# A change to a kernel

A Trainium2 kernel in Tile for eight cores. Each change is traced through the code before it is run; then its result is given, and at the end why.

## The inputs

From the reference program:

~~~python
kernel_name = 'mk_seq_preln_d1_jaxref_r4_206d28'
~~~

The reference program's inputs, by name, type and shape, before any split over the cores:

~~~text
L0_attn_x: bfloat16 [8, 1024, 256]
L0_attn_Wqkv: bfloat16 [256, 768]
L0_attn_Wo: bfloat16 [256, 256]
L0_attn_bo: bfloat16 [256]
L0_ffn_cn_w1: bfloat16 [256, 256]
L0_ffn_cn_b1: bfloat16 [256]
L0_ffn_cn_w2: bfloat16 [256, 128]
L0_ffn_cn_b2: bfloat16 [128]
L0_ffn_cn_w3: bfloat16 [128, 64]
L0_ffn_cn_b3: bfloat16 [64]
L0_ffn_cn_w4: bfloat16 [64, 1]
L0_ffn_cn_b4: bfloat16 [1]
L0_ffn_gc_w1: bfloat16 [256, 128]
L0_ffn_gc_b1: bfloat16 [128]
L0_ffn_gc_w2: bfloat16 [128, 64]
L0_ffn_gc_b2: bfloat16 [64]
L0_ffn_gc_w3: bfloat16 [64, 1]
L0_ffn_gc_b3: bfloat16 [1]
L0_ffn_adaptive_range: bfloat16 [1]
~~~

## The kernel

This version passes the check below. Parts that the changes do not touch are left out, as marked.

~~~python
from contextlib import ExitStack
import ml_dtypes
import numpy as np
from concourse import bass, mybir
from concourse.libnrt import get_dma_mask_from_physical, logical_to_physical_core_id, PhysicalAddress
BF = mybir.dt.bfloat16
F32 = mybir.dt.float32
ACT = mybir.ActivationFunctionType
ALU = mybir.AluOpType
T, C, H, D = 1024, 256, 16, 16
G = 4
EPS = 1e-5
def input_shard_spec():
    return {"L0_attn_x": (("core_a", "core_b", "hbm"), None, None)}
def _constants():
    half = D // 2
    inv = 1.0 / 10000.0 ** (np.arange(half, dtype=np.float64) / half)
    ang = np.arange(T, dtype=np.float64)[None, :] * inv[:, None]
    cos = np.repeat(np.cos(ang), 2, axis=0)
    sin = np.repeat(np.sin(ang), 2, axis=0)
    sin[0::2] *= -1.0
    trig = np.tile(np.concatenate([cos, sin], axis=0), (4, 1))
    bf = ml_dtypes.bfloat16
    return trig.astype(bf), np.eye(128).astype(bf)
def kernel(tc, ins, outs):
# ... lines 26 to 30 left out
    I = {k.replace("L0_", ""): v for k, v in ins.items()}
    with (
        tc.sbuf_pool(name="const", bufs=1) as cp,
        tc.sbuf_pool(name="work", bufs=3) as wp,
        tc.psum_pool(name="ps", bufs=1) as pp,
        ExitStack() as stack,
    ):
        sp = stack.enter_context(tc.psum_pool(name="scores", bufs=3))
        nc.scalar.preload_act_table_set("natural_log_exp_and_others")
        xv = I["attn_x"][0].rearrange("(t p) c -> p t c", p=128)
        x = cp.tile([128, 8, C], BF, name="x")
        nc.sync.dma_start(out=x[:, 0:4, :], in_=xv[:, 0:4, :])
        wqkv = cp.tile([128, 2, 768], BF, name="wqkv")
        nc.scalar.dma_start(out=wqkv[:], in_=I["attn_Wqkv"][:, :].rearrange("(k p) n -> p k n", p=128))
        eye = cp.tile([128, 128], BF, name="eye")
        nc.sync.dma_start(out=eye[:], in_=eye_d[:, :])
        trig = cp.tile([128, T], BF, name="trig")
        nc.scalar.dma_start(out=trig[:], in_=trig_d[:, :])
        nc.sync.dma_start(out=x[:, 4:8, :], in_=xv[:, 4:8, :])
        def load(key, shape, view):
            t = cp.tile(shape, BF, name="w_" + key)
            nc.sync.dma_start(out=t[:], in_=view)
            return t
# ... lines 54 to 57 left out
        w4 = cp.tile([128, 2], BF, name="w4")
        nc.gpsimd.memset(w4[:], 0.0)
        b3 = cp.tile([128, 1], BF, name="b3")
        for j in range(2):
# ... lines 62 to 64 left out
            )
        b1 = load("b1", [128, 2], I["ffn_cn_b1"][:].rearrange("(k p) -> p k", p=128))
        b2 = load("b2", [128, 1], I["ffn_cn_b2"][:].rearrange("(p o) -> p o", o=1))
        b4 = load("b4", [128, 1], I["ffn_cn_b4"][:].partition_broadcast(128))
# ... lines 69 to 76 left out
        wq = cp.tile([128, 2, H, 32], BF, name="wq")
        wk = cp.tile([128, 2, H, 32], BF, name="wk")
        V = cp.tile([128, 8, H, 32], BF, name="V")
        xn = cp.tile([128, 8, C], BF, name="xn")
        xnT = cp.tile([128, 2, T], BF, name="xnT")
        Qa = cp.tile([128, G, T], BF, name="Qa")
        Ka = cp.tile([128, G, T], BF, name="Ka")
        Kr = cp.tile([128, G, T], BF, name="Kr")
        On = cp.tile([128, 8, C], BF, name="On")
        recs = cp.tile([128, 8, H], F32, name="recs")
        OT = cp.tile([128, 2, T], BF, name="OT")
        xb = cp.tile([128, 8, C], F32, name="xb")
        x1 = cp.tile([128, 8, C], F32, name="x1")
        x0 = cp.tile([128, 8, C], BF, name="x0")
        x0T = cp.tile([128, 2, T], BF, name="x0T")
        j0 = cp.tile([128, 8, C], BF, name="j0")
        n0 = cp.tile([128, 8, C], BF, name="n0")
        AB = cp.tile([128, 8, 2 * C], BF, name="AB")
        warm = cp.tile([128, 512], BF, name="warm")
        one = cp.tile([128, 1], BF, name="one")
        nc.gpsimd.memset(one[:], 1.0)
        ones = cp.tile([128, 1], BF, name="ones")
        nc.gpsimd.memset(ones[:], 1.0 / T)
        eps = cp.tile([128, 1], F32, name="eps")
        nc.gpsimd.memset(eps[:], EPS)
        tri = cp.tile([128, 2, 128], BF, name="tri")
        nc.gpsimd.memset(tri[:], 1.0)
        nc.gpsimd.affine_select(
            tri[:], tri[:], pattern=[[0, 2], [1, 128]], compare_op=ALU.is_ge, fill=0.0, base=0, channel_multiplier=-1
        )
        vcopy = nc.vector.tensor_copy
        def ln_stats(src, t0, n):
            mv = wp.tile([128, n, 2], F32, name="bnmv", bufs=3)
            for i in range(n):
                st = wp.tile([128, 6], F32, name="bnst", bufs=3)
                nc.vector.bn_stats(st[:], src[:, t0 + i, :])
                nc.vector.bn_aggr(mv[:, i, :], st[:])
            return mv
        def ln_apply(src, dst, t0, n, mv):
            r = wp.tile([128, n], F32, name="rstd", bufs=3)
            nc.scalar.activation(r[:], mv[:, :, 1], ACT.Ln, bias=eps[:])
            nc.scalar.activation(r[:], r[:], ACT.Exp, scale=-0.5)
            for i in range(n):
                nc.vector.tensor_scalar(
                    dst[:, t0 + i, :], src[:, t0 + i, :], mv[:, i, 0:1], r[:, i : i + 1], ALU.subtract, ALU.mult
                )
        misc_from = [(pp, "misc", 1)]
        I32 = mybir.dt.int32
        def newton_steps(src, dst, t0, n, mean, sq):
            u = wp.tile([128, n], F32, name="nv", bufs=3)
            nc.vector.tensor_scalar(u[:], sq, 0.5 / C, 0.5 * EPS, ALU.mult, ALU.add)
            yield
            y = wp.tile([128, n], F32, name="ny", bufs=3)
            nc.vector.tensor_scalar(y[:].bitcast(I32), u[:].bitcast(I32), 1, None, ALU.logical_shift_right)
            yield
            nc.vector.tensor_scalar(y[:].bitcast(I32), y[:].bitcast(I32), -1, 0x5F3759DF - (1 << 22), ALU.mult, ALU.add)
            yield
            t = wp.tile([128, n], F32, name="nt", bufs=3)
            for _ in range(2):
                nc.vector.tensor_tensor(t[:], y[:], y[:], ALU.mult)
                yield
                nc.vector.tensor_tensor(t[:], t[:], u[:], ALU.mult)
                yield
                nc.vector.scalar_tensor_tensor(y[:], t[:], 1.5, y[:], ALU.subtract, ALU.mult)
                yield
            for i in range(n):
                nc.vector.tensor_scalar(
                    dst[:, t0 + i, :], src[:, t0 + i, :], mean[:, i : i + 1], y[:, i : i + 1],
                    ALU.subtract, ALU.mult,
                )
                yield
        def ln_newton(src, dst, t0, n, mv):
            u = wp.tile([128, n], F32, name="nv", bufs=3)
            nc.vector.tensor_scalar(u[:], mv[:, :, 1], EPS, 0.5, ALU.add, ALU.mult)
            y = wp.tile([128, n], F32, name="ny", bufs=3)
            nc.vector.tensor_scalar(y[:].bitcast(I32), u[:].bitcast(I32), 1, None, ALU.logical_shift_right)
            nc.vector.tensor_scalar(y[:].bitcast(I32), y[:].bitcast(I32), -1, 0x5F3759DF - (1 << 22), ALU.mult, ALU.add)
            t = wp.tile([128, n], F32, name="nt", bufs=3)
            for _ in range(2):
# ... lines 156 to 162 left out
        def misc(shape, dt, name):
            pool, tag, bufs = misc_from[0]
            return pool.tile(shape, dt, name=name, tag=tag, bufs=bufs)
        def transposes(src, dstT, t0, n, eng):
            ps = misc([128, 2, n, 128], BF, "tp")
            for i in range(n):
                for k in range(2):
                    nc.tensor.transpose(ps[:, k, i, :], src[:, t0 + i, k * 128 : (k + 1) * 128], eye[:])
            eng(dstT[:, :, t0 * 128 : (t0 + n) * 128], ps[:].rearrange("p k a b -> p k (a b)"))
        def project(w, dst, g, qt, ps):
            sl = slice(qt * 512, (qt + 1) * 512)
            for k in range(2):
                nc.tensor.matmul(
                    ps, w[:, k, 4 * g : 4 * g + 4, :].rearrange("p h d -> p (h d)"), xnT[:, k, sl],
                    start=(k == 0), stop=(k == 1),
                )
            nc.vector.tensor_tensor(dst[:, g, sl], ps, trig[:, sl], ALU.mult)
        swap = [i ^ 16 for i in range(32)]
        def rotate_k(g, c0, w):
            ks = wp.tile([128, 512], BF, name="ks", bufs=2)
            nc.vector.stream_shuffle(ks[:, 0:w], Ka[:, g, c0 : c0 + w], mask=swap)
            nc.vector.tensor_tensor(Kr[:, g, c0 : c0 + w], Ka[:, g, c0 : c0 + w], ks[:, 0:w], ALU.add)
        def project_k(g, qt, ps):
            project(wk, Ka, g, qt, ps)
            rotate_k(g, qt * 512, 512)
        def values(t, n, ps, eng):
            for j in range(n):
                for k in range(2):
                    nc.tensor.matmul(
                        ps[:, j, :], xnT[:, k, (t + j) * 128 : (t + j + 1) * 128], wqkv[:, k, 512:768],
                        start=(k == 0), stop=(k == 1),
                    )
            eng(V[:, t : t + n, :, 0:16], ps.rearrange("p j (h d) -> p j h d", d=16))
        def f_q(g, qt):
            return lambda: project(wq, Qa, g, qt, misc([128, 512], F32, "qp")[:])
        def f_k(g, qt):
            return lambda: project_k(g, qt, misc([128, 512], F32, "kp")[:])
        def f_v(t):
            return lambda: values(t, 2, misc([128, 2, C], F32, "vp")[:], vcopy)
        def units(qt):
            d = 4 * qt
            u = [[(kb, 0, 512, 0)] for kb in range(d)]
            return u + [[(d, 0, 512, 0)], [(d + 1, 128, 384, 0), (d + 3, 384, 128, 384)], [(d + 2, 256, 256, 0)]]
# ... lines 206 to 208 left out
        def scores(s, pair):
            g, qt, unit, _ = steps[s]
            S = sp.tile([128, 2, 512], F32, name="S", tag="S", bufs=3)
            P = wp.tile([128, 2, 512], BF, name="P", bufs=8)
# ... lines 213 to 222 left out
            width = sum(u[2] for u in unit)
            nc.scalar.activation(P[:, :, 0:width], S[:, :, 0:width], ACT.Exp, scale=D**-0.5)
            for kb, c0, w, off in unit:
                if kb >= 4 * qt and s >= len(steps) - 2:
# ... lines 227 to 234 left out
        def weighted(s):
            g, qt, unit, i = steps[s]
            if i == 0:
                Os[g, qt] = pp.tile([128, 512], F32, name="O", tag="O", bufs=1)
            O = Os[g, qt]
            n = len(units(qt))
            for kb, c0, w, off in unit:
                for pair in range(2):
                    P = Ps[s, pair]
# ... lines 244 to 251 left out
        def normalize(g, t, osb, n, parts=False):
            steps = normalized(g, t, osb, n)
            if parts:
                return steps
            for _ in steps:
                pass
# ... lines 258 to 265 left out
            nc.vector.reciprocal(rec, ps[:, :, :, 16:17])
            yield
            nc.vector.tensor_tensor(
                On[:, t : t + n, 64 * g : 64 * g + 64].rearrange("p t (h d) -> p t h d", d=16),
                ps[:, :, :, 0:16], rec.to_broadcast([128, n, 4, 16]), ALU.mult,
            )
            yield
        def flip(k, t, n, eng):
            ps = misc([128, n, 128], BF, "flip")
            for i in range(n):
                nc.tensor.transpose(ps[:, i, :], On[:, t + i, k * 128 : (k + 1) * 128], eye[:])
            eng(OT[:, k, t * 128 : (t + n) * 128], ps[:].rearrange("p a b -> p (a b)"))
        def finish_group(g, qt):
            osbs[g, qt] = wp.tile([128, 512], BF, name="osb", bufs=2)
            vcopy(osbs[g, qt][:], Os[g, qt][:])
        def out_proj(t, ks, dst):
            ps = misc([128, 2, C], F32, "yp")
            for j in range(2):
                for k in ks:
                    nc.tensor.matmul(
                        ps[:, j, :], OT[:, k, (t + j) * 128 : (t + j + 1) * 128], wo[:, k, :],
                        start=(k == ks[0]), stop=(k == ks[-1]),
                    )
            nc.vector.tensor_tensor(dst[:, t : t + 2, :], ps[:], xb[:, t : t + 2, :], ALU.add)
        def twist(t):
            q = [x0[:, t : t + 2, 64 * m : 64 * m + 64] for m in range(4)]
            z = [j0[:, t : t + 2, 64 * m : 64 * m + 64] for m in range(4)]
            nc.gpsimd.tensor_copy(z[0], q[2])
            nc.gpsimd.tensor_scalar(z[1], q[3], -1.0, None, ALU.mult)
            nc.gpsimd.tensor_scalar(z[2], q[0], -1.0, None, ALU.mult)
            nc.gpsimd.tensor_copy(z[3], q[1])
            nc.vector.tensor_scalar(n0[:, t : t + 2, :], x0[:, t : t + 2, :], -1.0, None, ALU.mult)
        def f_ab(t, eng):
            def go():
                ps = misc([128, 2 * C], F32, "abp")
                for k in range(2):
                    nc.tensor.matmul(
                        ps[:], x0T[:, k, t * 128 : (t + 1) * 128], wAB[:, k, :], start=(k == 0), stop=(k == 1)
                    )
                eng(AB[:, t, :], ps[:])
            return go
        gpart = cp.tile([128, 2], F32, name="gs0")
        gm = cp.tile([128, 2], BF, name="gmean")
        th0 = cp.tile([128, 4], F32, name="th0")
        def gsum(t0):
            ps = misc([128, 2], F32, "gm")
            for t in range(t0, t0 + 4):
                for k in range(2):
                    nc.tensor.matmul(
                        ps[:, k : k + 1], x0[:, t, k * 128 : (k + 1) * 128], ones[:],
                        start=(t == t0 and k == 0), stop=(t == t0 + 3), skip_group_check=True,
                    )
            if t0:
                nc.vector.tensor_tensor(gm[:], ps[:], gpart[:], ALU.add)
            else:
                nc.vector.tensor_copy(gpart[:], ps[:])
        mvs = {}
        def first_half():
            def stats(t):
                out_proj(t, [0, 1], x1)
                mvs[t] = ln_stats(x1, t, 2)
            def apply(t):
                ln_apply(x1, x0, t, 2, mvs[t])
                twist(t)
            return stats, apply
        for dst, off, copy in ((wk, 256, nc.gpsimd.tensor_copy), (wq, 0, nc.gpsimd.tensor_copy)):
            src = wqkv[:, :, off : off + 256]
            for k in range(2):
                copy(dst[:, k, :, 0:16], src[:, k, :].rearrange("p (h d) -> p h d", d=16))
                s5 = src[:, k, :].rearrange("p (h i two) -> p h i two", i=8, two=2)
                d5 = dst[:, k, :, 16:32].rearrange("p h (i two) -> p h i two", two=2)
                copy(d5[:, :, :, 0], s5[:, :, :, 1])
                copy(d5[:, :, :, 1], s5[:, :, :, 0])
        nc.gpsimd.memset(V[:, :, :, 16:32], 1.0)
        def s_half():
            return sp.tile([128, 2, 512], F32, name="kq0", tag="S", bufs=3)[:, 0, :]
        def rstd(mv, n):
            r = wp.tile([128, n], F32, name="rstd", bufs=3)
            nc.scalar.activation(r[:], mv[:, :, 1], ACT.Ln, bias=eps[:])
            nc.scalar.activation(r[:], r[:], ACT.Exp, scale=-0.5)
            return r
        def shift(mv, r, n):
            nb = wp.tile([128, n], F32, name="nmean", bufs=3)
            nc.vector.scalar_tensor_tensor(nb[:], mv[:, :, 0], -1.0, r[:], ALU.mult, ALU.mult)
            return nb
        def apply_act(t, nb, r, i):
            nc.scalar.activation(
                xn[:, t, :], x[:, t, :], ACT.Identity, bias=nb[:, i : i + 1], scale=r[:, i : i + 1]
            )
        def apply_dve(t, mv, r, i):
            nc.vector.tensor_scalar(
                xn[:, t, :], x[:, t, :], mv[:, i, 0:1], r[:, i : i + 1], ALU.subtract, ALU.mult
            )
        def stats_into(mv, i, t):
            st = wp.tile([128, 6], F32, name="bnst", bufs=3)
            nc.vector.bn_stats(st[:], x[:, t, :])
            nc.vector.bn_aggr(mv[:, i, :], st[:])
        def flip_xn(t, n, dsts):
            for i in range(n):
                for k in range(2):
                    nc.tensor.transpose(dsts[k][:, i * 128 : (i + 1) * 128], xn[:, t + i, k * 128 : (k + 1) * 128], eye[:])
        def s_bf(name):
            return sp.tile([128, 2, 512], BF, name=name, tag="S", bufs=3)
        def start():
# ... lines 370 to 373 left out
            mv = [wp.tile([128, 2, 2], F32, name=f"mv{i}", bufs=1) for i in range(4)]
# ... lines 375 to 387 left out
            stats_into(mv[2], 0, 4)
            nc.scalar.copy(xnT[:, 0, 0:512], ta[:])
            vcopy(xnT[:, 1, 0:512], tb)
            stats_into(mv[2], 1, 5)
            r2 = rstd(mv[2], 2)
# ... lines 393 to 408 left out
            project(wq, Qa, 1, 0, pp.tile([128, 512], F32, name="q10", tag="O", bufs=1)[:])
# ... lines 410 to 415 left out
            values(0, 2, pp.tile([128, 2, C], F32, name="v0", tag="O", bufs=1)[:], vcopy)
            scores(2, 1)
            r3 = rstd(mv[3], 2)
            values(2, 2, misc([128, 2, C], F32, "v2")[:], vcopy)
            scores(3, 0)
            scores(3, 1)
            for i in range(2):
                apply_dve(6 + i, mv[3], r3, i)
        sgn = cp.tile([128, 1], F32, name="sgn")
        nc.gpsimd.memset(sgn[0:64, :], 1.0)
        nc.gpsimd.memset(sgn[64:128, :], -1.0)
        wAB = cp.tile([128, 2, 2 * C], BF, name="wAB")
        for k in range(2):
            nc.gpsimd.tensor_copy(wAB[:, k, 0:C], w1[:, k, :])
        nc.gpsimd.tensor_scalar(wAB[:, 0, C:], w1[:, 1, :], sgn[:], -1.0, ALU.mult, ALU.mult)
        nc.gpsimd.tensor_scalar(wAB[:, 1, C:], w1[:, 0, :], sgn[:], None, ALU.mult)
        g3r = cp.tile([64, 128], BF, name="g3r")
        nc.gpsimd.tensor_copy(g3r[:], g3[:].to_broadcast([64, 128]))
        b4h = cp.tile([128, 1], F32, name="b4h")
        nc.gpsimd.tensor_scalar(b4h[:], b4[:], 0.5, None, ALU.mult)
        gb3h = cp.tile([128, 1], F32, name="gb3h")
        nc.gpsimd.tensor_scalar(gb3h[:], gb3[:], 0.5, None, ALU.mult)
        c3 = cp.tile([128, 1], F32, name="c3")
        nc.gpsimd.tensor_scalar(c3[:], ar[:], 0.3, None, ALU.mult)
        c7 = cp.tile([128, 1], F32, name="c7")
        nc.gpsimd.tensor_scalar(c7[:], ar[:], 0.7, None, ALU.mult)
        mine = cp.tile([128, 8, C], BF, name="mine")
        cA = cp.tile([128, 1], F32, name="cA")
        def global_net():
# ... lines 445 to 449 left out
            gh1 = wp.tile([128, 1], BF, name="gh1s")
            nc.scalar.activation(gh1[:], ps[:], ACT.Gelu, bias=gb1[:])
            yield "PE", 0.03, 0.0
            ps = misc([64, 1], F32, "gh2")
            nc.tensor.matmul(ps[:], g2[:], gh1[:], start=True, stop=True)
            yield "ACT", 0.15, 0.0
            gh2 = wp.tile([64, 1], BF, name="gh2s")
            nc.scalar.activation(gh2[:], ps[:], ACT.Gelu, bias=gb2[:])
            yield "PE", 0.03, 0.0
            ps = misc([128, 1], F32, "gh3")
            nc.tensor.matmul(ps[:], g3r[:], gh2[:], start=True, stop=True)
            yield "ACT", 0.15, 0.0
            thg = wp.tile([128, 1], F32, name="thg")
            nc.scalar.activation(thg[:], ps[:], ACT.Tanh, bias=gb3h[:], scale=0.5)
            yield "DVE", 0.15, 0.0
            nc.vector.tensor_scalar(cA[:], thg[:], c7[:], 0.1, ALU.mult, ALU.add)
        HOP = 0.2
        chunks = [(0, 4), (4, 2), (6, 2)]
        def net(c, cyc):
            t0, n = chunks[c]
            w, half = 128 * n, 64 * n
            h1 = wp.tile([128, 2, 512], BF, name="h1", bufs=4)
            p1 = (0.11 if cyc else 0.11) * n
            yield "PE", (2 if cyc else 0.5) * p1, 0.16 * n if cyc else 0.0
            h1p = []
            for m in range(2):
                ps = fp.tile([128, 512], F32, name="h1p", tag="f", bufs=6)
                h1p.append(ps)
                if cyc == 0:
                    for k in range(2):
                        if (m, k) != (0, 0):
                            yield "PE", 0.5 * p1, HOP
                        nc.tensor.matmul(
                            ps[:, 0:w], w1[:, k, m * 128 : (m + 1) * 128], x0T[:, k, t0 * 128 : t0 * 128 + w],
                            start=(k == 0), stop=(k == 1),
                        )
                else:
                    for i in range(n):
                        for q, d in enumerate(state[c, "diag"][i]):
                            nc.tensor.matmul(
                                ps[:, i * 128 : (i + 1) * 128],
                                AB[:, t0 + i, q * C + m * 128 : q * C + (m + 1) * 128], d,
                                start=(q == 0), stop=(q == 1), skip_group_check=True,
                            )
            yield "ACT", 0.3 + 0.22 * n, p1
            for m in range(2):
                nc.scalar.activation(h1[:, m, 0:w], h1p[m][:, 0:w], ACT.Gelu, bias=b1[:, m : m + 1])
            yield "PE", 0.16 * n, 0.08 * n
            ps = fp.tile([128, 512], F32, name="h2p", tag="f", bufs=6)
            for k in range(2):
                nc.tensor.matmul(ps[:, 0:w], w2[:, k, :], h1[:, k, 0:w], start=(k == 0), stop=(k == 1))
            yield "ACT", 0.15 + 0.11 * n, 0.0
            h2 = wp.tile([128, 512], BF, name="h2", bufs=4)
            nc.scalar.activation(h2[:, 0:w], ps[:, 0:w], ACT.Gelu, bias=b2[:])
            yield "PE", 0.08 * n, 0.0
            ps = fp.tile([128, 260], F32, name="h3p", tag="f", bufs=6)
            for j in range(2):
                nc.tensor.matmul(
                    ps[64 * j : 64 * j + 64, 0:half], w3[:], h2[:, j * half : (j + 1) * half], start=True, stop=True,
                    skip_group_check=True, tile_position=(0, 64 * j),
                )
            yield "ACT", 0.15 + 0.055 * n, 0.0
            h3 = wp.tile([128, 256], BF, name="h3", bufs=4)
            nc.scalar.activation(h3[:, 0:half], ps[:, 0:half], ACT.Gelu, bias=b3[:])
            yield "PE", 0.05, 0.0
            for i in range(n // 2):
                nc.tensor.matmul(
                    ps[:, 256 + i : 256 + n : n // 2], h3[:, i * 128 : (i + 1) * 128], w4[:], start=True, stop=True,
                    skip_group_check=True,
                )
            yield "ACT", 0.15, 0.0
            th = th0 if (c, cyc) == (0, 0) else wp.tile([128, n], F32, name=f"th{n}", bufs=4)
            nc.scalar.activation(th[:], ps[:, 256 : 256 + n], ACT.Tanh, bias=b4h[:], scale=0.5)
            state[c, "th"] = th
        def update(c, cyc):
            t0, n = chunks[c]
            def small(name):
                return wp.tile([128, n], F32, name=f"{name}{n}", bufs=4)
            cn = small("cn")
            nc.vector.tensor_scalar(cn[:], state[c, "th"][:], c3[:], cA[:], ALU.mult, ALU.add)
            if cyc == 2:
                for i in range(n):
                    base, js = state[c, "pre"][i]
                    nc.vector.scalar_tensor_tensor(
                        mine[:, t0 + i, :], js, cn[:, i : i + 1], base, ALU.mult, ALU.add
                    )
                return
            if cyc == 0:
                state[c, "c1"] = cn
                vs = (None, cn)
            else:
                c1 = state[c, "c1"]
                a, b, t = small("a"), small("b"), small("t")
                nc.vector.tensor_tensor(t[:], cn[:], c1[:], ALU.mult)
                nc.vector.tensor_tensor(b[:], cn[:], c1[:], ALU.add)
                nc.vector.tensor_scalar(a[:], t[:], -1.0, 1.0, ALU.mult, ALU.add)
                vs = state[c, "ab"] = (a, b)
            ds = []
            for i in range(n):
                dd = []
                for v in vs:
                    if v is None:
                        dd.append(eye[:])
                        continue
                    d = wp.tile([128, 128], BF, name="diag", bufs=16)
                    nc.vector.tensor_scalar(d[:], eye[:], v[:, i : i + 1], None, ALU.mult)
                    dd.append(d[:])
                ds.append(dd)
            state[c, "diag"] = ds
        def prefinal(c):
            t0, n = chunks[c]
            state[c, "pre"] = []
            for i in range(0, n, 2):
                yield "PE", 0.95, 0.0
                js = pp.tile([128, 2, C], F32, name="js", tag=("O", "misc")[i // 2 if c == 0 else c - 1], bufs=1)
                s2 = fp.tile([128, 2, C], F32, name="s2", tag="f", bufs=6)
                for dst, u, v in ((s2, x0, j0), (js, j0, n0)):
                    for j in range(2):
                        da, db = state[c, "diag"][i + j]
# ... lines 569 to 573 left out
                        )
                yield "DVE", 0.6, 0.4
                base = wp.tile([128, 2, C], F32, name="base", bufs=4)
                nc.vector.tensor_tensor(base[:], s2[:], x1[:, t0 + i : t0 + i + 2, :], ALU.add)
                state[c, "pre"] += [(base[:, j, :], js[:, j, :]) for j in range(2)]
        bad = cp.tile([1, 1], mybir.dt.int32, name="bad")
        DEN_MIN, DEN_MAX = 1e-20, 1e25
        low = cp.tile([128, 8 * H], F32, name="low")
        good = cp.tile([128, 8 * H], BF, name="good")
        def check_ranges():
            r = recs[:].rearrange("p t h -> p (t h)")
            return (
                lambda: nc.vector.tensor_scalar(low[:], r, 1.0 / DEN_MIN, None, ALU.is_le),
                lambda: nc.vector.scalar_tensor_tensor(good[:], r, 1.0 / DEN_MAX, low[:], ALU.is_ge, ALU.mult),
            )
        def count_bad():
            ps = misc([1, 8 * H], F32, "goods")
            nc.tensor.matmul(ps[:], one[:], good[:], start=True, stop=True)
            total = wp.tile([1, 1], F32, name="total", bufs=1)
            nc.vector.reduce_sum(total[:], ps[:], axis=mybir.AxisListType.X)
            nc.vector.tensor_scalar(bad[:], total[:], -1.0, float(128 * 8 * H), ALU.mult, ALU.add)
        def exact_softmax():
            span = 896 + T
            spare = AB[:].rearrange("p t c -> p (t c)")
            after = spare[:, 2048 : 2048 + span]
            before = j0[:].rearrange("p t c -> p (t c)")[:, 0:span]
# ... lines 600 to 604 left out
            zero = wp.tile([128, 128], BF, name="zero", bufs=1)
            nc.gpsimd.memset(zero[:], 0.0)
            pick = spare[:, 0:2048].rearrange("p (h m) -> p h m", h=H)
            vcopy(pick, eye[:, 0:H].unsqueeze(2).to_broadcast([128, H, 128]))
            maxT = n0[:].rearrange("p t c -> p (t c)")[:, 0:T]
            rows = wp.tile([128, 4], F32, name="rows", bufs=1)
# ... lines 611 to 614 left out
            with tc.For_i(0, 8, hint_engines=()) as t:
                top = wp.tile([128, 2, H], F32, name="top", bufs=2)
                with tc.For_i(0, G, hint_engines=()) as g:
                    for j in range(4):
                        qz = wp.tile([128, 128], BF, name="qz", bufs=4)
                        nc.vector.tensor_scalar(
                            qz[:], Qa[:, ds(g, 1), ds(t * 128, 128)].squeeze(1), rows[:, j : j + 1], None, ALU.mult
                        )
                        for half in range(2):
# ... lines 624 to 626 left out
                            nc.vector.tensor_tensor(
                                ps[:], ps[:], after[:, ds(896 + half * 512 - t * 128, 512)], ALU.add
                            )
                            nc.vector.reduce_max(
                                top[:, half : half + 1, ds(4 * g + j, 1)].squeeze(1), ps[:], axis=mybir.AxisListType.X
                            )
                neg = wp.tile([128, 128], BF, name="neg", bufs=2)
                nc.vector.memset(neg[:], 0.0)
                nc.vector.tensor_tensor(top[:, 0, :], top[:, 0, :], top[:, 1, :], ALU.max)
                nc.vector.tensor_scalar(neg[:, 0:H], top[:, 0, :], -1.0, None, ALU.mult)
                ps = misc([128, 128], BF, "maxp")
                nc.tensor.transpose(ps[:], neg[:], eye[:])
                vcopy(maxT[:, ds(t * 128, 128)], ps[:])
            O = [pp.tile([128, 512], F32, name="Ox", tag=tag, bufs=1) for tag in ("O", "misc")]
            with tc.For_i(0, G, hint_engines=()) as g:
# ... lines 642 to 645 left out
                with tc.For_i(0, 8, hint_engines=()) as kb:
                    vb = wp.tile([128, 4, 32], BF, name="vb", bufs=2)
                    vcopy(vb[:], V[:, ds(kb, 1), ds(4 * g, 4), :].squeeze(1))
                    kz = wp.tile([128, 4, 128], BF, name="kz", bufs=2)
                    for j in range(4):
                        nc.vector.tensor_scalar(
                            kz[:, j, :], Kr[:, ds(g, 1), ds(kb * 128, 128)].squeeze(1), rows[:, j : j + 1], None, ALU.mult
                        )
                    for qt in range(2):
                        qs = slice(qt * 512, qt * 512 + 512)
                        for h in range(4):
# ... lines 657 to 666 left out
                            nc.vector.tensor_tensor(
                                ps[:], ps[:], before[:, ds(896 + qt * 512 - kb * 128, 512)], ALU.add
                            )
                            P = wp.tile([128, 512], BF, name="Px", bufs=4)
                            nc.scalar.activation(P[:], ps[:], ACT.Exp, scale=D**-0.5)
                            nc.tensor.matmul(
                                O[qt][r : r + 32, :], vb[:, h, :], P[:],
                                start=False, stop=False, skip_group_check=True, tile_position=(0, r),
                            )
                for qt in range(2):
                    osb = wp.tile([128, 512], BF, name="osb", bufs=2)
                    vcopy(osb[:], O[qt][:])
                    ps = misc([128, 4, 4, 32], BF, "ot")
                    for i in range(4):
# ... lines 681 to 683 left out
                    rec = wp.tile([128, 4, 4, 1], F32, name="recx", bufs=2)
# ... lines 685 to 689 left out
            for t in range(8):
                nc.vector.tensor_tensor(xb[:, t, :], x[:, t, :], bo[:], ALU.add)
            sums = wp.tile([128, 8, 2], F32, name="sums", bufs=1)
            with tc.For_i(0, 8, hint_engines=()) as t:
                on = wp.tile([128, C], BF, name="onx", bufs=1)
                vcopy(on[:], On[:, ds(t, 1), :].squeeze(1))
                ot = wp.tile([128, 2, 128], BF, name="otx", bufs=1)
                ps = misc([128, 2, 128], BF, "flip")
                for k in range(2):
                    nc.tensor.transpose(ps[:, k, :], on[:, k * 128 : (k + 1) * 128], eye[:])
                vcopy(ot[:], ps[:])
                ps = misc([128, C], F32, "yp")
                for k in range(2):
                    nc.tensor.matmul(ps[:], ot[:, k, :], wo[:, k, :], start=(k == 0), stop=(k == 1))
                xx = wp.tile([128, 1, C], F32, name="xx", bufs=1)
                nc.vector.tensor_tensor(xx[:], ps[:].unsqueeze(1), xb[:, ds(t, 1), :], ALU.add)
                vcopy(x1[:, ds(t, 1), :], xx[:])
                xt = wp.tile([128, 1, C], BF, name="xt", bufs=1)
                ln_newton(xx, xt, 0, 1, ln_stats(xx, 0, 1))
                vcopy(x0[:, ds(t, 1), :], xt[:])
                ps = misc([128, 2, 128], BF, "tp")
                part = misc([128, 2], F32, "gm")
                for k in range(2):
                    xk = xt[:, 0, k * 128 : (k + 1) * 128]
                    nc.tensor.transpose(ps[:, k, :], xk, eye[:])
                    nc.tensor.matmul(part[:, k : k + 1], xk, ones[:], start=True, stop=True, skip_group_check=True)
                vcopy(x0T[:, :, ds(t * 128, 128)], ps[:])
                vcopy(sums[:, ds(t, 1), :].squeeze(1), part[:])
            nc.vector.reduce_sum(gpart[:], sums[:].rearrange("p t k -> p k t"), axis=mybir.AxisListType.X)
            vcopy(gm[:], gpart[:])
            for t in (0, 2, 4, 6):
                twist(t)
            with tc.For_i(0, 4, hint_engines=()) as t:
                ps = misc([128, 2 * C], F32, "abp")
                for k in range(2):
                    nc.tensor.matmul(
                        ps[:], x0T[:, k, ds(t * 128, 128)], wAB[:, k, :], start=(k == 0), stop=(k == 1)
                    )
                vcopy(AB[:, ds(t, 1), :].squeeze(1), ps[:])
            for _ in net(0, 0):
                pass
        post_stats, post_apply = first_half()
        def f_norm(g, qt):
            return lambda: normalize(g, 4 * qt, osbs[g, qt], 4)
        def f_flip(k, qt):
            return lambda: flip(k, 4 * qt, 4, vcopy)
        def f_part(t):
            return lambda: out_proj(t, [0], xb)
        def f_stats(t):
            return lambda: post_stats(t)
        def f_apply(t):
            return lambda: post_apply(t)
        plan = {
            2: [lambda: transposes(xn, xnT, 4, 4, vcopy)], 3: [f_q(0, 1)], 4: [f_norm(0, 0)], 5: [f_k(0, 1)], 6: [f_v(4)],
            7: [f_norm(1, 0)], 8: [f_v(6)], 9: [f_q(1, 1)], 10: [f_q(2, 0)], 11: [f_k(1, 1)], 12: [f_q(3, 0)],
            14: [f_norm(0, 1)], 15: [f_k(2, 0)], 16: [f_k(3, 0)], 17: [f_k(2, 1)], 18: [f_flip(0, 0)], 19: [f_q(2, 1)],
            21: [f_norm(1, 1)], 22: [f_q(3, 1)],
            23: [f_flip(0, 1)], 24: [f_norm(2, 0)], 25: [f_part(4)], 26: [f_part(6)], 27: [f_norm(3, 0)],
            28: [f_k(3, 1)], 29: [f_flip(1, 0)], 30: [f_stats(0)], 31: [f_stats(2)], 32: [f_apply(0), f_apply(2)],
            34: [f_norm(2, 1)], 35: [lambda: transposes(x0, x0T, 0, 4, vcopy)], 36: [lambda: gsum(0)],
        }
        N = len(steps)
        ET = mybir.EngineType
        sent = [(0, 2), (2, 2), (4, 2), (6, 2)]
        every = [cp.tile([128, 8, n, C], BF, name=f"every{k}") for k, (_, n) in enumerate(sent)]
# ... lines 755 to 758 left out
        with tc.manual_schedule(engines={ET.PE, ET.Activation, ET.DVE, ET.Pool}):
            start()
            for s in range(N + 1):
# ... lines 762 to 768 left out
                if 16 <= s < 24:
                    t = s - 16
                    nc.gpsimd.tensor_tensor(xb[:, t, :], x[:, t, :], bo[:], ALU.add)
                for f in plan.get(s, ()):
                    f()
# ... lines 774 to 777 left out
            state = {}
            thread = net(0, 0)
            for _ in range(3):
                next(thread)
            g, qt = G - 1, 1
            osb = wp.tile([128, 512], BF, name="osb", bufs=2)
            for c0 in (0, 256):
                vcopy(osb[:, c0 : c0 + 256], Os[g, qt][:, c0 : c0 + 256])
            steps = [normalize(g, t, osb[:, (t - 4) * 128 : (t - 2) * 128], 2, parts=True) for t in (4, 6)]
            for _ in range(2):
                for step in steps:
                    next(step)
            next(thread)
            for step in steps:
                next(step)
            mark_low, mark_good = check_ranges()
            mark_low()
            for t in (4, 6):
                flip(1, t, 2, vcopy)
            mark_good()
            sums, sqs = [wp.tile([128, 4], F32, name=f"ln{i}", bufs=1) for i in range(2)]
            means = wp.tile([128, 4], F32, name="ln2", bufs=1)
            for t in (4, 6):
                ps = misc([128, 2, C], F32, "yp")
                for j in range(2):
                    nc.tensor.matmul(
                        ps[:, j, :], OT[:, 1, (t + j) * 128 : (t + j + 1) * 128], wo[:, 1, :], start=True, stop=True
                    )
                for j in range(2):
                    i = t - 4 + j
                    nc.vector.scalar_tensor_tensor(
                        x1[:, t + j, :], ps[:, j, :], 1.0, xb[:, t + j, :], ALU.mult, ALU.add,
                        accum_out=sums[:, i : i + 1],
                    )
                    nc.vector.tensor_scalar(means[:, i : i + 1], sums[:, i : i + 1], 1.0 / C, None, ALU.mult)
                    square = wp.tile([128, C], BF, name="square", bufs=2)
                    nc.scalar.activation(
                        square[:], x1[:, t + j, :], ACT.Square, bias=means[:, i : i + 1], scale=-1.0,
                        accum_out=sqs[:, i : i + 1],
                    )
            next(thread)
            next(thread)
            count_bad()
            lns = [newton_steps(x1, x0, t, 2, means[:, t - 4 : t - 2], sqs[:, t - 4 : t - 2]) for t in (4, 6)]
            for which in (0, 0, 0, 0, 1, 0, 1, 0, 1, 0, 1, 0, 1, 0, 1, 0, 1, 0, 1, 1, 1, 1):
                next(lns[which], None)
            abs_ = [f_ab(t, nc.scalar.copy) for t in range(4)]
            abs_[0]()
            next(thread)
            next(thread)
            abs_[1]()
            next(thread)
            next(thread)
            abs_[2]()
            for _ in thread:
                pass
            abs_[3]()
            wrong = nc.values_load(bad[0:1, 0:1], min_val=0, max_val=128 * 8 * H)
            gsum(4)
            for t in (4, 6):
                transposes(x0, x0T, t, 2, nc.scalar.copy)
        for t in (4, 6):
            twist(t)
        with tc.If(wrong != 0):
            exact_softmax()
        threads, free = {}, {"PE": 0.0, "ACT": 0.0, "DVE": 0.0}
        def spawn(name, gen, at, bias):
            part = next(gen, None)
            if part:
                threads[name] = [at, gen, part, bias]
        def drain(name):
            if name in threads:
                for _ in threads.pop(name)[1]:
                    pass
        def f_abs(c):
            t0, n = chunks[c]
            for t in range(t0, t0 + n):
                yield "PE", 0.5, 0.0
                ps = misc([128, 2 * C], F32, "abp")
                for k in range(2):
                    nc.tensor.matmul(
                        ps[:], x0T[:, k, t * 128 : (t + 1) * 128], wAB[:, k, :], start=(k == 0), stop=(k == 1)
                    )
                yield "DVE", 0.6, 0.0
                vcopy(AB[:, t, :], ps[:])
        now = [0.0]
        def life(c, first):
            n = chunks[c][1]
            for cyc in range(first, 3):
                if cyc == 1:
                    drain(("ab", c))
                for k, part in enumerate(net(c, cyc)):
                    if k == 1 and cyc == 0:
                        spawn(("ab", c), f_abs(c), now[0], 0.1)
                    if k == (2 if c == 0 else 4) and cyc == 2:
                        spawn(("pre", c), prefinal(c), now[0], 0.3)
                    yield part
                yield "DVE", 0.3 + (0.35 + 0.33 * n if cyc == 1 else 0.163 * n if cyc == 0 else 0.4 * n), 0.0
                if cyc == 2:
                    drain(("pre", c))
                update(c, cyc)
        def common():
            yield from global_net()
            yield "DVE", 1.0, 0.0
            update(0, 0)
            yield from life(0, 1)
        with tc.manual_schedule(engines={ET.PE, ET.Activation, ET.DVE}):
            spawn(0, common(), 0.0, 0.0)
            spawn(1, life(1, 0), 0.0, 0.2)
            spawn(2, life(2, 0), 0.0, 0.3)
            while threads:
                def start_of(name):
                    at, _, (engine, _, lead), bias = threads[name]
                    return max(at + HOP - lead, free[engine])
                name = min(threads, key=lambda k: start_of(k) + threads[k][3])
                at, gen, (engine, cost, lead), bias = threads[name]
                begin = start_of(name)
                end = max(begin + cost, at + HOP + 0.1)
                free[engine] = begin + cost
                now[0] = end
                part = next(gen, None)
                if part is None:
                    threads.pop(name, None)
                else:
                    threads[name][0], threads[name][2] = end, part
        def route(arm, rank):
            first = arm.logical - arm.logical % 8
            node = arm.node_id_4 & 1
            src = logical_to_physical_core_id(first + rank, node, trn_type="TRN2")
            dst = logical_to_physical_core_id(first, node, trn_type="TRN2")
            return PhysicalAddress.from_phys(dst), get_dma_mask_from_physical(src, dst)
        for arm in tc.SwitchCoreId([ET.Pool, ET.SP], n=512):
            rank = arm.logical % 8
# ... lines 911 to 930 left out
~~~

## The check

Each version is built for the chip and then run in the instruction-level simulator with its race detector on. The run must end, and the outputs must be finite and agree with the reference within bounds. A version can fail by a data race, a semaphore race, a deadlock, NaN or inf, wrong values, a read of memory that it has not written, or a refusal by the build. The simulator fills memory that was never written with NaN and refuses most reads of bytes that still belong to an earlier tile. Tile gives a tile its slot at its first write; tiles of one tag take their slots in the order in which the code first writes them, while other ready work may be reordered; a deadlock over slots is found when the kernel is built. The race detector takes semaphore waits and drains, with what follows from them, as order. Queue order serves between TensorE's matmuls and transposes, except in the row-tile case below; on another engine it does not order a compute instruction's write after an earlier compute instruction's read, whatever the distance. It also counts as data races, when nothing orders them, two engines on one PSUM bank and 32-partition quadrant, reads included; two matmuls from different row tiles of one tiling mode into one bank and quadrant; and two Pool instructions in which different Q7 cores both read or both write the same 16 partitions, the cores being counted from each operand's start partition. A wait on an engine's compute instruction covers its earlier compute instructions. Most reads of SBUF or PSUM bytes last written under another tensor's name are refused, padding included.

## Change 1, to the kernel above

~~~diff
--- before.py
+++ after.py
@@ -124,7 +124,7 @@
         I32 = mybir.dt.int32
         def newton_steps(src, dst, t0, n, mean, sq):
             u = wp.tile([128, n], F32, name="nv", bufs=3)
-            nc.vector.tensor_scalar(u[:], sq, 0.5 / C, 0.5 * EPS, ALU.mult, ALU.add)
+            nc.vector.tensor_scalar(u[:], sq, 0.5 / C**3, 0.5 * EPS, ALU.mult, ALU.add)
             yield
             y = wp.tile([128, n], F32, name="ny", bufs=3)
             nc.vector.tensor_scalar(y[:].bitcast(I32), u[:].bitcast(I32), 1, None, ALU.logical_shift_right)
@@ -287,13 +287,17 @@
                         start=(k == ks[0]), stop=(k == ks[-1]),
                     )
             nc.vector.tensor_tensor(dst[:, t : t + 2, :], ps[:], xb[:, t : t + 2, :], ALU.add)
-        def twist(t):
+        def twist_j(t):
             q = [x0[:, t : t + 2, 64 * m : 64 * m + 64] for m in range(4)]
             z = [j0[:, t : t + 2, 64 * m : 64 * m + 64] for m in range(4)]
             nc.gpsimd.tensor_copy(z[0], q[2])
             nc.gpsimd.tensor_scalar(z[1], q[3], -1.0, None, ALU.mult)
             nc.gpsimd.tensor_scalar(z[2], q[0], -1.0, None, ALU.mult)
             nc.gpsimd.tensor_copy(z[3], q[1])
+        def twist(t):
+            twist_j(t)
+            negate(t)
+        def negate(t):
             nc.vector.tensor_scalar(n0[:, t : t + 2, :], x0[:, t : t + 2, :], -1.0, None, ALU.mult)
         def f_ab(t, eng):
             def go():
@@ -472,6 +476,8 @@
             p1 = (0.11 if cyc else 0.11) * n
             yield "PE", (2 if cyc else 0.5) * p1, 0.16 * n if cyc else 0.0
             h1p = []
+            def first_gelu(m):
+                nc.scalar.activation(h1[:, m, 0:w], h1p[m][:, 0:w], ACT.Gelu, bias=b1[:, m : m + 1])
             for m in range(2):
                 ps = fp.tile([128, 512], F32, name="h1p", tag="f", bufs=6)
                 h1p.append(ps)
@@ -479,6 +485,8 @@
                     for k in range(2):
                         if (m, k) != (0, 0):
                             yield "PE", 0.5 * p1, HOP
+                        if (c, cyc, m, k) == (0, 0, 1, 1):
+                            first_gelu(0)
                         nc.tensor.matmul(
                             ps[:, 0:w], w1[:, k, m * 128 : (m + 1) * 128], x0T[:, k, t0 * 128 : t0 * 128 + w],
                             start=(k == 0), stop=(k == 1),
@@ -492,8 +500,8 @@
                                 start=(q == 0), stop=(q == 1), skip_group_check=True,
                             )
             yield "ACT", 0.3 + 0.22 * n, p1
-            for m in range(2):
-                nc.scalar.activation(h1[:, m, 0:w], h1p[m][:, 0:w], ACT.Gelu, bias=b1[:, m : m + 1])
+            for m in range(1 if (c, cyc) == (0, 0) else 0, 2):
+                first_gelu(m)
             yield "PE", 0.16 * n, 0.08 * n
             ps = fp.tile([128, 512], F32, name="h2p", tag="f", bufs=6)
             for k in range(2):
@@ -719,7 +727,7 @@
             vcopy(gm[:], gpart[:])
             for t in (0, 2, 4, 6):
                 twist(t)
-            with tc.For_i(0, 4, hint_engines=()) as t:
+            with tc.For_i(0, 2, hint_engines=()) as t:
                 ps = misc([128, 2 * C], F32, "abp")
                 for k in range(2):
                     nc.tensor.matmul(
@@ -809,35 +817,36 @@
                         x1[:, t + j, :], ps[:, j, :], 1.0, xb[:, t + j, :], ALU.mult, ALU.add,
                         accum_out=sums[:, i : i + 1],
                     )
-                    nc.vector.tensor_scalar(means[:, i : i + 1], sums[:, i : i + 1], 1.0 / C, None, ALU.mult)
                     square = wp.tile([128, C], BF, name="square", bufs=2)
                     nc.scalar.activation(
-                        square[:], x1[:, t + j, :], ACT.Square, bias=means[:, i : i + 1], scale=-1.0,
+                        square[:], x1[:, t + j, :], ACT.Square, bias=sums[:, i : i + 1], scale=-float(C),
                         accum_out=sqs[:, i : i + 1],
                     )
+            nc.vector.tensor_scalar(means[:], sums[:], 1.0 / C, None, ALU.mult)
             next(thread)
             next(thread)
+            abs_ = [f_ab(t, nc.scalar.copy) for t in range(2)]
+            lns = [newton_steps(x1, x0, t, 2, means[:, t - 4 : t - 2], sqs[:, t - 4 : t - 2]) for t in (4, 6)]
+            for _ in range(2):
+                next(lns[0])
             count_bad()
-            lns = [newton_steps(x1, x0, t, 2, means[:, t - 4 : t - 2], sqs[:, t - 4 : t - 2]) for t in (4, 6)]
-            for which in (0, 0, 0, 0, 1, 0, 1, 0, 1, 0, 1, 0, 1, 0, 1, 0, 1, 0, 1, 1, 1, 1):
-                next(lns[which], None)
-            abs_ = [f_ab(t, nc.scalar.copy) for t in range(4)]
-            abs_[0]()
+            for f in abs_:
+                f()
+            for which in (0, 0, 0, 1, 0, 1, 0, 1, 0, 1, 0, 1, 0, 1, 0, 1):
+                next(lns[which])
             next(thread)
             next(thread)
-            abs_[1]()
+            transposes(x0, x0T, 4, 2, vcopy)
             next(thread)
-            next(thread)
-            abs_[2]()
+            for _ in range(3):
+                next(lns[1])
+            wrong = nc.values_load(bad[0:1, 0:1], min_val=0, max_val=128 * 8 * H)
+            gsum(4)
+            transposes(x0, x0T, 6, 2, nc.scalar.copy)
             for _ in thread:
                 pass
-            abs_[3]()
-            wrong = nc.values_load(bad[0:1, 0:1], min_val=0, max_val=128 * 8 * H)
-            gsum(4)
-            for t in (4, 6):
-                transposes(x0, x0T, t, 2, nc.scalar.copy)
         for t in (4, 6):
-            twist(t)
+            twist_j(t)
         with tc.If(wrong != 0):
             exact_softmax()
         threads, free = {}, {"PE": 0.0, "ACT": 0.0, "DVE": 0.0}
@@ -851,15 +860,22 @@
                     pass
         def f_abs(c):
             t0, n = chunks[c]
-            for t in range(t0, t0 + n):
+            for t in range(2 if c == 0 else t0, t0 + n):
                 yield "PE", 0.5, 0.0
                 ps = misc([128, 2 * C], F32, "abp")
                 for k in range(2):
                     nc.tensor.matmul(
                         ps[:], x0T[:, k, t * 128 : (t + 1) * 128], wAB[:, k, :], start=(k == 0), stop=(k == 1)
                     )
-                yield "DVE", 0.6, 0.0
-                vcopy(AB[:, t, :], ps[:])
+                if c == 0:
+                    yield "ACT", 0.5, 0.0
+                    nc.scalar.copy(AB[:, t, :], ps[:])
+                else:
+                    yield "DVE", 0.6, 0.0
+                    vcopy(AB[:, t, :], ps[:])
+            if c > 0:
+                yield "DVE", 0.2, HOP
+                negate(t0)
         now = [0.0]
         def life(c, first):
             n = chunks[c][1]
@@ -883,6 +899,7 @@
             yield from life(0, 1)
         with tc.manual_schedule(engines={ET.PE, ET.Activation, ET.DVE}):
             spawn(0, common(), 0.0, 0.0)
+            spawn(("ab", 0), f_abs(0), 0.0, 0.1)
             spawn(1, life(1, 0), 0.0, 0.2)
             spawn(2, life(2, 0), 0.0, 0.3)
             while threads:
~~~

### Trace

1. The hunks in order.
   - `newton_steps`: the factor becomes `0.5 / C**3`.
   - `twist` is split into `twist_j` (Pool, `j0`) and `negate` (DVE, `n0`).
   - `net`: a closure `first_gelu`. For `(c, cyc) == (0, 0)`, half 0 of `h1` is issued before matmul (1,1), and the later loop runs only m = 1.
   - `exact_softmax`: the AB loop goes from 4 trips to 2.
   - Tail: Square takes `sums` as bias and -C as scale, `means` is computed once, and `abs_` has two entries. The `lns` steps are redistributed, the transposes of tiles 4 and 6 are separated, and `twist_j` replaces `twist`.
   - `f_abs`: chunk 0 covers t = 2, 3 with ACT copies, and chunks 1 and 2 end with `negate`. `("ab", 0)` is spawned.

2. Is the new scale of the squares consistent? Square now sees `sums - C*x1`, which is C·(mean − x1). Its square summed over 256 columns is C²·C·var. Multiplying by `0.5 / C**3` gives 0.5·var, and 0.5·EPS is added as before. ScalarE computes func(scale·in + bias) in fp32, as the Trainium skill's ScalarE page says, and `sums[:, i : i + 1]` is a legal F32 per-partition bias written by `accum_out` just before. The single `means` operation reads all four columns of `sums` after all four `accum_out` writes. The arithmetic closes.

3. Does `first_gelu(0)` read a finished bank? `net(0, 0)` has these yields: Y1 at the start, Y2 before (0,1), Y3 before (1,0), Y4 before (1,1), Y5 ACT, Y6 PE for h2, Y7 ACT, Y8 PE for h3, Y9 ACT, Y10 PE, Y11 ACT. Three `next` calls reach Y3 and one more reaches Y4, which issues (1,0). The following two reach Y5 (`first_gelu(0)` and matmul (1,1)) and Y6 (`first_gelu(1)`). At the first of these `h1p` holds two tiles, and tile 0 has had its k = 0 and k = 1 matmuls, the second with `stop`. The gelu reads `h1p[0]` while the matmul writes `h1p[1]`, a separate PSUM tile and so another bank. Each half of `h1` is written exactly once.

4. The remaining `thread` calls: two reach Y8, one reaches Y9, and `for _ in thread` finishes with the h3 gelu, the last matmul and the tanh. The tanh still writes `th0`, so this generator is fully consumed.

5. Are `newton_steps` generators fully consumed too? With n = 2 the yields are u, the shift and the magic multiply-add (3), then `for _ in range(2):` with three each (6), then `for i in range(n):` with the final `dst` write (2). That makes 11 instructions, one per `next`. The old tuple had 22 entries, 11 zeros and 11 ones, which matches the count.

6. The new count for `lns[0]`: `for _ in range(2): next(lns[0])` gives 2. The tuple `(0, 0, 0, 1, 0, 1, 0, 1, 0, 1, 0, 1, 0, 1, 0, 1)` is two zeros followed by seven pairs (0, 1), which is 9 zeros and 7 ones. So 2 + 9 = 11, and tiles 4 and 5 of `x0` are both written before `transposes(x0, x0T, 4, 2, vcopy)`.

7. The new count for `lns[1]`: 7 from the tuple and 3 from `for _ in range(3): next(lns[1])`, 10 in all. Calls 1 to 3 do u, shift and magic, 4 to 9 the two Newton rounds, and call 10 the `tensor_scalar` for i = 0, writing `x0[:, 6, :]`. Call 11, for i = 1, never happens. No later printed line advances `lns[1]`, and a dropped generator emits nothing.

8. Does anything else write `x0[:, 7, :]` on the ordinary path? `f_apply(0)` and `f_apply(2)` cover tiles 0 to 3, and `lns[0]` covers 4 and 5. `exact_softmax` writes all eight, but only under `tc.If(wrong != 0)` and after the reads below. `x0` is a `bufs=1` tile of the constant pool and no printed line presets it. Lines 762 to 768 and 774 to 777 are left out, and nothing visible suggests a preset there.

9. The readers come directly after. `gsum(4)` runs `for t in range(t0, t0 + 4)` and at t = 7 loads `x0[:, 7, k * 128 : ...]` as the stationary operand. `transposes(x0, x0T, 6, 2, nc.scalar.copy)` reads tile 7 at i = 1. Later `twist_j(6)` and `negate(6)` read it too. These bytes were never written, so the simulator holds NaN there. The matmul carries NaN into `ps` and then `gm`, and the transpose carries it into `x0T` columns 896 to 1023, which feed `net(2, 0)`. Nothing discards it: `gm` feeds `global_net`, which is partly left out.

10. Could the build refuse earlier over slots? `f_abs(0)` interleaves with `global_net`, so with one `misc` slot the abp matmul would be traced before the gh1 gelu. The printed `exact_softmax` holds both `"O"` and `"misc"` of `pp` as `O` while calling `misc(...)` in the loop. That implies `misc_from[0]` has been moved to another pool, probably in the left-out lines, and `fp` has six slots of tag "f". A short run of the selector has thread 0 issue gh1, ab0 its matmul, and thread 0 the gelu, before either net thread advances. Only two tiles are open there. A later pile-up beyond six is not excluded, but none is shown.

11. The other moves. `life(0, 1)` drains `("ab", 0)` at cyc 1 before AB tiles 2 and 3 are read. `n0` tiles 4 to 7 are negated in `("ab", 1)` and `("ab", 2)`, drained at cyc 1 before `prefinal` at cyc 2. After the fallback path two AB tiles suffice, since `f_abs(0)` writes 2 and 3 afterwards. These hold.

12. Weighing: the missing eleventh step is certain on every schedule, and a PSUM slot cycle is merely possible. The first use of tile 7 reads NaN fill in the constant pool, with no earlier tile's bytes there to be refused, so the likeliest report is NaN on the way. A report naming an unwritten read is the near alternative. The forecast is a failure by NaN.

Verdict before the run: it produces NaN or inf (chance of passing: 4 in 100).

### Result

The version read memory that it had not written, or went out of bounds.

~~~text
concourse.bass_interp.WorkerFailure: Worker process crashed during simulation: 1 (exit code 1), 2 (exit code 1), 3 (exit code 1), 4 (exit code 1), 5 (exit code 1), 6 (exit code 1), 7 (exit code 1), 8 (exit code 1)
Worker 1 raised RuntimeError: Attempt to read data for sbuf tensor x0_166 (id: 40) accessed memory that's partially uninitialized
(The other workers' errors are in this exception's `raised`, and on stderr.)
~~~

## Trying a fix

Step 7 found this fault, and step 9 its readers. Worker 1's `x0_166` (id 40), "partially uninitialized", is the `x0` whose tile 7 misses the eleventh `lns[1]` call. A repair must supply that call before `gsum(4)`; `range(3)` is the short count.

~~~diff
--- before.py
+++ after.py
@@ -839,5 +839,5 @@
             transposes(x0, x0T, 4, 2, vcopy)
             next(thread)
-            for _ in range(3):
+            for _ in range(4):
                 next(lns[1])
             wrong = nc.values_load(bad[0:1, 0:1], min_val=0, max_val=128 * 8 * H)
~~~

With 7 calls in the tuple and 4 after it, `lns[1]` makes all 11, and `x0[:, 7, :]` is written before `gsum(4)` and the transposes of tile 6. The eleventh call still ends on a `yield`, so it raises no StopIteration. No tile is added, and the build had already accepted the slots. The remaining risk is a race or wrong value in the moved copies that the first read hid; steps 2, 3 and 11 make that unlikely. Chance of passing: 92 in 100.

The patched version passed the check.

The run confirms that the eleventh `next(lns[1])` was what was missing, and that no race or wrong value in the moved copies lay behind the first read; it was not run on a chip. The patch cures the fault: the write of `x0[:, 7, :]` is emitted ahead of its readers, and no wait is added by hand. It gives up no part of the change. Of the other generators whose calls the change deals out anew, `lns[0]` gets its eleven and `thread` is run to its end. The calls on `normalized` are not changed, and part of that generator is left out of the printed code.

## Why change 1 failed

The deciding rule, that most reads of never-written bytes are refused, comes from the check's description and the message. Before the change, the tuple of 22 entries gave each of the two generators its eleven calls ahead of `gsum(4)`, which protected tile 7.

The message does not name the reading instruction. It may be an instruction of `twist_j(6)` on Pool, which reads tiles 6 and 7 in one access.

On a chip (not run) the missing instruction leaves stale SBUF bytes in tile 7, which feed the mean and `x0T`, so the results would be wrong there too; this follows from the code.

The trace in hindsight. The deciding steps that hold are 5 to 8. Recounting gives the same numbers, also for `lns[0]` in step 6 and for the eleven yields of `net(0, 0)` in step 3.

Step 12 is false in "the likeliest report is NaN on the way": the simulator refused the read itself as partially uninitialized, which the step had as its near alternative. Step 9's account of NaN being carried into `gm` and `x0T` accordingly never took place in the run.

The slot doubt of step 10 rested on left-out lines. The failing version already reached the simulator, and the patched version, which keeps that interleaving, built and passed, so no slot deadlock exists there. The new Square scale and the early gelu passed with it.

To carry over. When a generator's steps are dealt out by hand through several `next` loops, add up the calls for each generator and compare them with its yields, plus one call for any code after the last yield.
